# A change to a kernel

A Trainium2 kernel in raw Bass. Each change is traced through the code before it is run; then its result is given, and at the end why.

## The inputs

From the reference program:

~~~python
kernel_name = 'mk_decoder_postln_d1_seqx_r4_331bc4'
~~~

The reference program's inputs, by name, type and shape:

~~~text
x: float32 [16, 112, 1024]
ctx_4096: float32 [16, 375, 1024]
L0_attn_Wqkv: float32 [1024, 768]
L0_attn_bqkv: float32 [768]
L0_attn_Wo: float32 [256, 1024]
L0_attn_bo: float32 [1024]
L0_xattn_Wq: float32 [1024, 1024]
L0_xattn_bq: float32 [1024]
L0_xattn_Wk: float32 [1024, 1024]
L0_xattn_bk: float32 [1024]
L0_ffn_gate_qweight: int32 [128, 2752]
L0_ffn_gate_scales: float32 [8, 2752]
L0_ffn_gate_qzeros: int32 [8, 344]
L0_ffn_gate_g_idx: int32 [1024]
L0_ffn_up_qweight: int32 [128, 2752]
L0_ffn_up_scales: float32 [8, 2752]
L0_ffn_up_qzeros: int32 [8, 344]
L0_ffn_up_g_idx: int32 [1024]
L0_ffn_down_qweight: int32 [344, 1024]
L0_ffn_down_scales: float32 [21, 1024]
L0_ffn_down_qzeros: int32 [21, 128]
L0_ffn_down_g_idx: int32 [2752]
~~~

## The kernel

This version passes the check below. Parts that the changes do not touch are left out, as marked.

~~~python
from contextlib import ExitStack
import numpy as np
import concourse.bass as bass
from concourse import mybir
F32 = mybir.dt.float32
F16 = mybir.dt.float16
BF16 = mybir.dt.bfloat16
I32 = mybir.dt.int32
U32 = mybir.dt.uint32
ALU = mybir.AluOpType
ACT = mybir.ActivationFunctionType
AX = mybir.AxisListType
RMAX = bass.bass_isa.ReduceOp.max
P = 128
EPS = 1e-5
PASSES = ((0, 0), (0, 1), (1, 0))
def decoder_layer(nc, t_in, out):
    x_d, ctx_d = t_in["x"], t_in["ctx_4096"]
    NB, S, D = x_d.shape
    CTX = ctx_d.shape[1]
# ... lines 21 to 24 left out
    KC = D // P
    HC = HD // P
    GB = 4
    NG = NB // GB
    TG = GB * S
    NT = NB * S
    NI = -(-FF // P)
    FP = NI * P
# ... lines 33 to 35 left out
    CP = [min(P, CTX - c * P) for c in range(-(-CTX // P))]
    CC = len(CP)
    XS = 1024.0
# ... lines 39 to 43 left out
    assert NG == 4 and NB % GB == 0 and TG <= 512 and D == 2 * HALF and NI % 2 == 0 and TT % 2 == 0 and KC == 8 and LASTC == P // 2
    assert 4 * GU == 32 and 3 * GD <= 64 and GD <= 32 and FF // 8 * GU == 64 * QZ and GU * FF % P == 0 and FF % 64 == 0
    x1_d = nc.dram_tensor("x1_scratch", (NT, D), F32).ap()
    x2_d = nc.dram_tensor("x2_scratch", (NT, D), F32).ap()
    x1p_d = nc.dram_tensor("x1_parts_scratch", (NT, 2 * D), F16).ap()
    wd_d = nc.dram_tensor("down_weights_scratch", (NI - 2, P, 2 * D), F16).ap()
    h_d = nc.dram_tensor("h_scratch", (TT, P, NI, 2, P), F16).ap()
# ... lines 51 to 54 left out
    with ExitStack() as ctx:
# ... lines 56 to 60 left out
        arena = sb("arena", [P, ARENA // 4], F32)
        def carve(byte, shape, dt):
            size = {F32: 4, I32: 4, U32: 4, F16: 2, BF16: 2}[dt]
            n = int(np.prod(shape)) * size
            assert byte % 4 == 0 and n % 4 == 0 and byte + n <= ARENA, (byte, n)
            v = arena[:, byte // 4:(byte + n) // 4]
            if dt is not F32:
                v = v.bitcast(dt)
            if len(shape) == 2:
                v = v.rearrange("p (a b) -> p a b", b=shape[1])
            elif len(shape) == 3:
                v = v.rearrange("p (a b c) -> p a b c", b=shape[1], c=shape[2])
            elif len(shape) == 4:
                v = v.rearrange("p (a b c d) -> p a b c d", b=shape[1], c=shape[2], d=shape[3])
            return v
        at_x2t = 0
        at_tab = at_x2t + KC * NT * 4
        at_rest = at_tab + 4 * 2 * D + 2 * FP + 2 * 2 * D
        at_xs = at_rest
        at_xt = at_xs + 2 * D * 4
        at_yo = at_xt + KC * TG * 4
        at_gt = at_yo + 2 * D * 4
        at_m = at_gt + KC * TG * 4
        at_ctx = at_m + KC * D * 4
        at_ctxt = at_ctx + 3 * CC * D * 4
        CTXP = CC * P
        at_pt3 = at_ctxt + KC * CTXP * 4
        at_ub = at_pt3 + CC * S * 4
        x2t = carve(at_x2t, [2, KC, NT], F16)
        wk = carve(at_x2t, [KC, D], F32)
        wkp = carve(at_x2t + 8 * D, [KC, 2, D], F16)
        unread = carve(at_x2t + KC * D * 4, [2, D], F32)
        wq = [carve(at_xs + i * KC * P * 4, [KC, P], F32) for i in range(2)]
        wqx = [carve(at_xt + i * KC * P * 4, [2, KC, P], F16) for i in range(2)]
        sel = [carve(at_tab + m * 4 * P, [2, P], BF16) for m in range(2)]
        tabc = [carve(at_tab + 8 * P + s * 8 * P, [2, 2 * P], BF16) for s in range(2)]
        selc = carve(at_tab + 24 * P, [P], BF16)
        tab_d = carve(at_tab + 28 * P, [D], BF16)
        xr3 = carve(at_tab + 28 * P + 2 * D, [2, D], F32)
        g_f = carve(at_tab + 28 * P + 10 * D, [2 * S], F32)
        x1p = carve(at_tab + 28 * P + 2 * D, [2, 2, D], F16)
        assert at_tab + 28 * P + 10 * D + 8 * S <= at_rest
        yo = carve(at_yo, [2, D], F32)
        xtp = carve(at_xt, [2, KC, TG], F16)
        gtp = carve(at_gt, [2, KC, TG], F16)
        acc_u = carve(at_xt + 2 * KC * P * 4, [D], F32)
        assert at_xt + 2 * KC * P * 4 + 4 * D <= at_yo
        part = carve(at_ctxt + 8 * D, [D], F32)
        assert 12 * D <= KC * CTXP * 4
# ... lines 110 to 113 left out
        otp = carve(at_gt + (2 * HC + 2) * TG * 4, [2, HC, TG], F16)
        m32 = carve(at_m - 8 * D, [KC, D], F32)
        mp = carve(at_m, [KC, 2, D], F16)
        wqkv = carve(at_m - 2 * 3 * HD * 4, [KC, 3 * HD], F32)
        wqp = carve(at_m, [KC, 2, 3 * HD], F16)
        wo = carve(at_xs, [HC, D], F32)
        wop = carve(at_m + KC * 3 * HD * 4, [HC, 2, D], F16)
        xs = carve(at_ctx, [GB, D], F32)
        v_sb = carve(at_ctx + GB * D * 4, [GB, HD], F32)
# ... lines 123 to 133 stand in the diff
        at_tmp = at_ctx + (GB + 2) * D * 4 + HD * 4
        idx_b = carve(at_tmp, [2, D], BF16)
        idx_w = carve(at_tmp + 4 * D, [FF], BF16)
        assert at_tmp + 4 * D + 2 * FF <= at_ctxt
        at_low = at_x2t + (KC * D + 2 * KC * P) * 4
        flat = [t_in[f"L0_ffn_{m}_scales"].shape[0] * t_in[f"L0_ffn_{m}_scales"].shape[1] // P
                for m in ("gate", "up", "down")]
        NFL = sum(flat)
        at_fl = [sum(flat[:m]) for m in range(4)]
# ... lines 143 to 145 left out
        qz = [carve(at_low + 10 * NFL + 4 * sum(NZ[:m]), [NZ[m]], U32) for m in range(2)]
        at_zi = at_low + 10 * NFL + 4 * sum(NZ)
        z_int = [carve(at_zi + 32 * sum(NZ[:m]), [8 * NZ[m]], U32) for m in range(2)]
        at_zb = at_zi + 32 * sum(NZ)
        z_bf = [carve(at_zb + 16 * sum(NZ[:m]), [8 * NZ[m]], BF16) for m in range(2)]
        at_ix = at_zb + 16 * sum(NZ)
        NX = (2 * KC, FF // 64)
        x_int = [carve(at_ix + 8 * sum(NX[:m]), [NX[m]], I32) for m in range(2)]
        x_neg = [carve(at_ix + 8 * sum(NX[:m]) + 4 * NX[m], [NX[m]], F32) for m in range(2)]
        at_xb = at_ix + 8 * sum(NX)
        x_bf = [carve(at_xb, [NX[0]], BF16), carve(at_xb + 2 * NX[0], [NX[1] + 1], BF16)]
        sel_w = carve(at_xb + 2 * sum(NX) + 2, [FP], BF16)
        assert at_xb + 2 * sum(NX) + 2 + 2 * FP <= at_tab
        SUMS = KC * NT * 4
        xsum = [carve(at_rest + i * SUMS // 2, [2, KC, NF], F16) for i in range(2)]
        at_f = at_rest + SUMS
        wgu = [None, None]
        wgu[0] = carve(at_f, [4 * OPS, 2, P], F16)
        at_f += OPS * 8 * P * 2
        wf32 = carve(at_f, [OPS * HALF], F32)
# ... lines 166 to 173 stand in the diff
        at_f += NT * 4
        wgu[1] = carve(at_f, [4 * OPS, 2, P], F16)
        at_spare = at_f + 8 * D
        at_f += OPS * 8 * P * 2
        wds = [carve(at_f + i * 4 * D, [2, D], F16) for i in range(2)]
# ... lines 179 to 184 left out
        assert at_f + 6 * TG * 4 <= ARENA and at_f + 2 * TG * 4 <= ARENA - 4 * D
        at_pair = at_tab + 28 * P + 2 * D
        xab = [carve(at_pair + i * 4 * D, [D], F32) for i in range(2)]
        tsum = [wf32[:, 4 * HALF:4 * HALF + D], carve(ARENA - 4 * D, [D], F32)]
        xabp = [carve(at_spare, [2, D], F16), carve(at_pair + 8 * D, [2, D], F16)]
        assert at_pair + 12 * D <= at_rest
        NWT = 14
        wdt = [carve(at_rest + (1 - k) * SUMS // 2, [NWT // 2, 2, D], F16) for k in range(2)]
        wdb = carve(at_x2t + 16 * D, [NI - 2 - NWT, 2, D], F16)
        assert NWT * 4 * D <= SUMS and 16 * D + (NI - 2 - NWT) * 4 * D <= at_tab
# ... lines 195 to 200 left out
        ht = [carve(at, [NI, 2, P], F16) for at in (at_pair, at_rest + SUMS)]
        assert NI * 4 * P <= at_rest - at_pair and NI * 4 * P <= OPS * 8 * P * 2
# ... lines 203 to 217 left out
        amx, amr, pw, fac = col("amx", 3), col("amr", 3), col("pw", 4), col("fac", 3)
# ... lines 219 to 225 left out
        cmx, cm1, pwc = col("cmx", CC + 1), col("cm1"), col("pwc")
        fc, il, ia = col("fc", GB), col("il", GB), col("ia", GB)
# ... lines 228 to 234 left out
        assert used[0] <= 224, used[0]
# ... lines 236 to 242 left out
        s_w0 = sem("wqkv_low_chunks_in"); s_w1 = sem("wqkv_high_chunks_in"); s_wo = sem("wo_in")
# ... lines 244 to 250 left out
        s_wol = sem("wo_lo_ready")
# ... lines 252 to 256 left out
        s_ch = sem("ctx_hi_ready"); s_cl = sem("ctx_lo_ready"); s_cm = sem("ctx_max_ready")
        s_cr = sem("ctx_max_rows_in_psum"); s_cs = sem("ctx_max_step"); s_cf = sem("ctx_factor_step"); s_ixo = sem("safe_indices_out")
        s_sc = sem("down_selection_in"); s_selo = sem("down_selection_out")
        s_ub = sem("u_rows_in_psum"); s_pv = sem("bqbk_parts"); s_pu = sem("bqWk_parts"); s_uc = sem("Wqbk_parts")
# ... lines 261 to 274 left out
        s_tin = [sem(f"table_input{i}_in") for i in range(3)]; s_t = sem("table_step"); s_amx = sem("scale_max_all")
        s_tabo = sem("tables_out")
        s_cx = [sem(f"ctx_chunk{c}_in") for c in range(CC)]
        s_ct = [sem(f"ctxT_slot{i}_in") for i in range(2)]; s_due = sem("ctxT_due")
# ... lines 279 to 289 left out
        s_z = sem("no_low_part"); s_wh = sem("weights_hi_ready"); s_wl = sem("weights_lo_ready")
        s_uo = sem("last_up_copied"); s_gp = sem("gate_in_psum"); s_up = sem("up_in_psum")
        s_si = sem("silu_ready"); s_hf = sem("h_f32_ready"); s_hh = sem("h_hi_ready"); s_hl = sem("h_lo_ready")
        s_ho = [sem(f"h_out{i}") for i in range(2)]
        s_ht = [sem(f"hT_in{i}") for i in range(2)]; s_h0 = sem("hT_of_tile0_in")
# ... lines 295 to 300 stand in the diff
        s_wkl, KL0 = s_wpl, KC
        s_wqs, QS0 = s_xm, NG
        s_wqh, QH0 = s_xr1, NG
        s_wql, QL0 = s_wol, HC
        s_pr, PR0 = s_qk, 2 * HC * NG
# ... lines 306 to 317 left out
        def rows(ap, n):
            return ap[bass.ds(n * S, S), :]
        x_rows = x_d.rearrange("b s d -> (b s) d")
        NLN = 2 * NB
        NGATHER = 3 * NI - 1
        def down_no(i):
            if isinstance(i, int) and i >= NI - 2:
                return NGATHER - NI + i
# ... lines 326 to 339 stand in the diff
            return psum[:, 0:2048] if known(q, 2) else psum[:, 2048:4096]
        def mixed_banks(s, b):
            return [bk[(2 * s + 3 * b + k) % 4][:, 0:TG] for k in range(4)]
        NPAIR = NB // 2
# ... lines 344 to 349 left out
        T = {}
        @block.vector
        def _(dve):
            for i in range(2):
                dve.sem_inc(s_yout[i], 16)
                dve.sem_inc(s_x1o[i], 16)
                dve.sem_inc(s_ho[i], 32)
                dve.sem_inc(s_fin[i], 16)
            dve.sem_inc(s_hf, 2)
            dve.sem_inc(s_hl, 1)
            dve.sem_inc(s_hh, 1)
            def norm_stats(y, k, summed, first):
# ... lines 362 to 366 left out
                dve.sem_inc(s_seen, 1)
# ... lines 368 to 384 left out
            def x_max(g):
                for b in range(GB):
                    dve.wait_ge(s_xs[b], 16 * g + 16)
                dve.tensor_reduce(xmx[0:S, :], xs[0:S, :, :].rearrange("p b d -> p (b d)"), AX.X, ALU.max,
                                  apply_absolute_value=True).then_inc(s_xm, 1)
            def x_factor(g):
                k = [0]
                def step(ins):
                    ins.then_inc(s_xf1, 1)
# ... lines 394 to 396 left out
                if known(g, 1):
                    w_step(dve.tensor_reduce(xmr, bk[4][:, 0:P], AX.X, ALU.max))
# ... lines 399 to 402 left out
            def group_factors(g):
                k = [0]
                def step(ins):
                    ins.then_inc(s_gf, 1)
# ... lines 407 to 413 left out
            def self_attention(g, more, beside=()):
# ... lines 415 to 423 left out
                dve.tensor_reduce(mx1[0:S, :], bk[2][0:S, 0:TG].rearrange("p (b k) -> p b k", b=GB), AX.X,
# ... lines 425 to 472 left out
            def step(ins):
                ins.then_inc(s_t, 1)
                steps[0] += 1
                dve.wait_ge(s_t, steps[0])
            def table_rows():
                dve.wait_ge(s_tin[0], 144)
                for m in range(3):
                    step(dve.tensor_reduce(amx[:, m:m + 1], s_all[:, at_fl[m]:at_fl[m + 1]], AX.X, ALU.max,
                                           apply_absolute_value=True))
                T["amx"] = steps[0]
# ... lines 483 to 487 left out
                T["idx"] = steps[0]
            def row_numbers():
# ... lines 490 to 510 left out
                for j in range(8):
                    step(dve.memset(four[:, j:j + 1].bitcast(U32), 15 << (4 * j)))
            def table_parts():
                dve.wait_ge(s_amx, 1)
                step(dve.tensor_scalar(amr, amr, 1e-15, None, ALU.max))
                step(dve.tensor_tensor(ghu, amr[:, 0:1], amr[:, 1:2], ALU.mult))
                step(dve.tensor_scalar(pw[:, 0:3].bitcast(I32), amr.bitcast(I32), 0x7F800000, None, ALU.bitwise_and))
# ... lines 518 to 539 left out
                for s in range(2):
                    step(dve.memset(tabc[s].rearrange("p a b -> p (a b)").bitcast(U32), 0))
                step(dve.memset(tab_d.bitcast(U32), 0))
                T["parts"] = steps[0]
            def select():
# ... lines 545 to 551 left out
                T["sel"] = steps[0]
            w_steps = [0]
            def w_step(ins):
                ins.then_inc(s_wf1, 1)
# ... lines 556 to 562 left out
            def wo_split():
                dve.wait_ge(s_wo, 16)
                dve.tensor_reduce(wmx[:, 2:3], wo.rearrange("p c n -> p (c n)"), AX.X, ALU.max,
# ... lines 566 to 574 left out
            def w_max(h):
                dve.wait_ge((s_w0, s_w1)[h], 16)
                dve.tensor_reduce(wmx[:, h:h + 1], wqkv[:, h * KC // 2:(h + 1) * KC // 2, :].rearrange("p c f -> p (c f)"),
                                  AX.X, ALU.max, apply_absolute_value=True).then_inc(s_wm, 1)
            def weight_factors():
                dve.wait_ge(s_wb, WB0 + 2 * KC)
                for m in range(2):
                    w_step(dve.tensor_reduce(wbm[:, m:m + 1], wsum[:, m * KC:(m + 1) * KC], AX.X, ALU.max))
                T["wbm"] = w_steps[0]
# ... lines 584 to 590 left out
                T["fwb"] = w_steps[0]
            w_step(dve.memset(xmx, 0.0))
            w_step(dve.memset(xmb, 0.0))
            for b in range(GB):
                dve.wait_ge(s_xs[b], 16)
                w_step(dve.tensor_reduce(xmb[0:S, b:b + 1], xs[0:S, b, :], AX.X, ALU.max, apply_absolute_value=True))
            dve.tensor_reduce(xmx, xmb, AX.X, ALU.max).then_inc(s_xm, 1)
# ... lines 598 to 603 left out
            w_step(dve.tensor_reduce(wmr[:, 0:1], bk[5][:, 0:2 * P], AX.X, ALU.max))
            w_step(dve.tensor_scalar(pww[:, 0:1], wmr[:, 0:1], LOW1, None, ALU.max))
            w_factor(0)
            T["fw"] = w_steps[0]
# ... lines 608 to 616 left out
            w_step(dve.tensor_reduce(abv, vb_b, AX.X, ALU.max, apply_absolute_value=True))
            T["fwo"] = w_steps[0] + 4
# ... lines 619 to 629 left out
            def softmax_in(n, b):
                dve.wait_ge(s_re, n + 1)
                dve.tensor_scalar(rr[0:S, b:b + 1], rr[0:S, b:b + 1], c0[0:S, :], D ** -0.5, ALU.add,
                                  ALU.mult).then_inc(s_rb, 1)
                dve.wait_ge(s_l, n + 1)
                dve.wait_ge(s_rb, n + 1)
                dve.tensor_scalar(sp_[0:S, 0:CTX], bk[5][0:S, 0:CTX], il[0:S, b:b + 1], rr[0:S, b:b + 1],
# ... lines 637 to 645 stand in the diff
                    dve.wait_ge(s_cs, n + 1)
                    dve.tensor_reduce(cm1, cmx, AX.X, ALU.max).then_inc(s_cm, 1)
            def context_largest(n):
                dve.wait_ge(s_cr, n + 1)
                dve.tensor_reduce(pwc, rows_of_max[0 if known(n, 2) else 1], AX.X, ALU.max).then_inc(s_cf, 1)
            def context_factor(n, b, undo=True):
                k = [1]
                def step(ins):
                    ins.then_inc(s_cf, 1)
# ... lines 655 to 657 left out
                step(dve.tensor_scalar(pwc.bitcast(I32), pwc.bitcast(I32), 0x7F800000, None, ALU.bitwise_and))
                if undo:
                    dve.tensor_scalar(il[:, b:b + 1], pwc, ig, None, ALU.mult)
                dve.tensor_scalar(ia[:, b:b + 1], pwc, 2.0 ** -14 / XS, None, ALU.mult)
                step(dve.reciprocal(fc[:, b:b + 1], pwc))
# ... lines 663 to 669 stand in the diff
                for c in range(CC):
                    ins = dve.scalar_tensor_tensor(pt3[0:CP[c], 1, c, :], bk[4][0:CP[c], c * P:c * P + S], XS,
                                                   pt3[0:CP[c], 0, c, :], ALU.mult, ALU.subtract)
                ins.then_inc(s_pl, 1)
            def masked(q, kind, s, e):
                if kind < 2:
                    w = wf32[:, kind * D:(kind + 1) * D]
                    dve.wait_ge(s_qw[s], 32 * (e + 1))
                    if not isinstance(q, int) or q >= 2:
                        dve.wait_ge(s_wh, q - 1)
                        dve.wait_ge(s_wl, q - 1)
                    words = qw_first if known(q, 2) else qw[s]
                    dve.tensor_tensor(w.bitcast(U32).rearrange("p (j n) -> p j n", j=8),
                                      words[kind].unsqueeze(1).to_broadcast([P, 8, P]),
                                      four.bitcast(U32).unsqueeze(2).to_broadcast([P, 8, P]),
                                      ALU.bitwise_and).then_inc(s_dq, 1)
                else:
                    w = wbuf_d
                    dve.wait_ge(s_qd, 16 * (NI + 1) if is_last(e) else 16 * (e + 1))
                    dve.tensor_scalar(w.bitcast(U32), w.bitcast(U32), nib.bitcast(U32), 15,
                                      ALU.logical_shift_right, ALU.bitwise_and).then_inc(s_dq, 1)
            def scaled(q, kind, done=None):
# ... lines 692 to 699 left out
                dve.tensor_tensor(w, w.bitcast(U32), zeros, ALU.subtract).then_inc(s_dq, 1)
# ... lines 701 to 749 left out
            def cross_attention(g, more):
                for b, n, has in batches(g, more):
                    if not known(n, 1):
                        normalise(n - 1, (b + 3) % GB, n + 1 if has(1) else None)
                        if has(1):
                            context_lo(n + 1, (b + 1) % GB, 1)
                    softmax_in(n, b)
# ... lines 757 to 769 stand in the diff
                        hidden(0, 0)
                    add_attended(n, b)
                    if known(n, NB) and n == NB - 2:
                        dequant(1, 1, 0, 0)
                    if has(2):
# ... lines 775 to 777 left out
            def factor_step(ins):
                ins.then_inc(s_fs, 1)
                k[0] += 1
                dve.wait_ge(s_fs, k[0])
            def largest_of_m(lo, hi, to):
                dve.wait_ge(s_me, 2 + hi)
                factor_step(dve.tensor_reduce(mgp[:, to:to + 1], m32[:, lo:hi, :].rearrange("p a b -> p (a b)"), AX.X,
                                              ALU.max, apply_absolute_value=True))
            x1_lo(NB - 1, GB - 1)
            dve.memset(cxp[0][96:P, CC - 1, :, :], 0.0)
# ... lines 788 to 794 stand in the diff
            dve.memset(cxp[1][96:P, CC - 1, :, :], 0.0)
            context_largest(0)
            context_factor(0, 0, False)
            largest_of_m(0, 5, 0)
# ... lines 799 to 805 stand in the diff
            dve.tensor_reduce(mag[:, 0:1], mgp, AX.X, ALU.max).then_inc(s_mm, 1)
            dve.wait_ge(s_v2e, 1)
            dve.tensor_reduce(mag[:, 1:2], v2, AX.X, ALU.max, apply_absolute_value=True).then_inc(s_mm, 1)
            dve.wait_ge(s_mf, 1)
            factor_step(dve.tensor_scalar(magr[:, 0:1], magr[:, 0:1], LOW, None, ALU.max))
# ... lines 811 to 818 left out
            T["fm"], T["g"] = FM, k[0]
# ... lines 820 to 827 left out
            for c in range(CC):
# ... lines 829 to 967 left out
        def _(pool):
            pool.memset(ident[:], 1.0).then_inc(s_cc, 1)
            pool.memset(mhalf, -0.5).then_inc(s_const, 1)
            pool.iota(rowid.bitcast(I32), pattern=[[0, 1]], base=0, channel_multiplier=1).then_inc(s_const, 1)
            pool.memset(ones[:], 1.0).then_inc(s_const, 1)
            pool.wait_ge(s_cc, 1)
            pool.affine_select(out=ident[:], in_=ident[:], compare_op=ALU.is_equal, fill=0.0, base=0,
# ... lines 975 to 978 left out
            def x_largest(g):
                pool.wait_ge(s_xm, g + 1)
                pool.sem_inc(s_seen2, 1)
                pool.partition_all_reduce(xmr, xmx, P, RMAX).then_inc(s_xr1, 1)
# ... lines 983 to 985 left out
            def bq_wk(lo, hi):
                for c in range(lo, hi):
                    pool.tensor_tensor(part, wk[:, c, :], bqc[:, c:c + 1].to_broadcast([P, D]), ALU.mult).then_inc(s_pu, 1)
                    pool.wait_ge(s_pu, 2 * c + 1)
                    pool.tensor_tensor(acc_v, acc_v, part, ALU.add).then_inc(s_pu, 1)
                    pool.wait_ge(s_pu, 2 * c + 2)
# ... lines 992 to 994 left out
            def wq_lo(m, i):
                pool.wait_ge(s_wqh, QH0 + m + 1)
                pool.tensor_tensor(wqx[i][:, 1], wq[i], wqx[i][:, 0], ALU.subtract).then_inc(s_wql, 1)
            def wq_bk(m, i):
                pool.wait_ge(s_wqs, QS0 + m + 1)
                pool.tensor_tensor(part.rearrange("p (c x) -> p c x", c=KC), wq[i],
                                   bkc.unsqueeze(2).to_broadcast([P, KC, P]), ALU.mult).then_inc(s_uc, 1)
                for k, w in enumerate((D // 2, D // 4, D // 8)):
                    pool.wait_ge(s_uc, 4 * m + k + 1)
                    to = part[:, 0:w] if w > P else acc_u[:, bass.ds(m * P, P)]
# ... lines 1005 to 1024 stand in the diff
            pool.partition_all_reduce(wmr[:, 2:3], wmx[:, 2:3], P, RMAX).then_inc(s_wr, 1)
# ... lines 1026 to 1034 stand in the diff
            for k, w in enumerate((KC // 2, KC // 4, KC // 8)):
# ... lines 1036 to 1050 stand in the diff
            with pool.Fori(2, KC // 2) as e:
                for i in range(2):
                    wq_lo(2 * e + i, i)
                    wq_bk(2 * e + i, i)
            def g_lo(k, y, q):
# ... lines 1056 to 1058 left out
            def x2_lo(n):
                pool.wait_ge(s_hi, n + 1)
                pool.tensor_tensor(x2p[0:S, 1, :], x2f[0:S, :], x2p[0:S, 0, :], ALU.subtract).then_inc(s_lo, 1)
# ... lines 1062 to 1065 left out
            def low_part(q, s, kind, sums=False):
                pool.wait_ge(s_wh, q + 1)
                if kind == 2:
                    ins = pool.tensor_tensor(wds[s][:, 1, :], wbuf_d, wds[s][:, 0, :], ALU.subtract)
                elif sums:
                    low_of_operands(s, 4, OPS)
                    ins = low_of_operands(s, 2, 4)
                else:
                    ins = low_of_operands(s, 2 * kind, 2 * kind + 2)
                ins.then_inc(s_wl, 1)
            def cross_attention(g, more):
                for b, n, has in batches(g, more):
                    if not known(n, 1):
                        inverse_std(NB + n - 1, S)
                    if has(2):
# ... lines 1081 to 1086 left out
                    if has(2):
# ... lines 1088 to 1091 left out
            pool.partition_all_reduce(magr, mag, P, RMAX).then_inc(s_mf, 1)
# ... lines 1093 to 1151 left out
        def _(act):
            act.sem_inc(s_me, 2)
            def x_hi(g, places):
                for k in places:
                    act.wait_ge(s_xt, KC * g + k + 1)
                    act.activation(xtp[:, 0, KC - 1 - k, :], bk[xt_bank[k % 4]][:, 0:TG], ACT.Identity, scale=fx).then_inc(s_xh, 1)
            def x1_hi(n, b, filled):
                act.wait_ge(s_n, n + 1)
                act.wait_ge(s_x1o[b % 2], 16 * filled)
                act.activation(x1p[0:S, b % 2, 0, :], yo[0:S, b % 2, :], ACT.Identity, scale=XS).then_inc(s_x1h, 1)
            wq_v = t_in["L0_xattn_Wq"].rearrange("(p c) x -> p c x", c=KC)
            def load_wq(m, i):
                act.dma_start(wq[i], wq_v[:, :, bass.ds(m * P, P)]).then_inc(s_wq[i], 16)
# ... lines 1165 to 1181 left out
            def wk_hi(c):
                act.activation(wk[:, c, :], wk[:, c, :], ACT.Identity, scale=fwb[:, 0:1]).then_inc(s_wks, 1)
# ... lines 1184 to 1186 left out
                act.activation(wkp[:, c, 0, :], wk[:, c, :], ACT.Identity).then_inc(s_wkh, 1)
            def wq_hi(m, i, fills):
                act.wait_ge(s_wq[i], 16 * fills)
                act.activation(wq[i], wq[i], ACT.Identity, scale=fwb[:, 1:2]).then_inc(s_wqs, 1)
                act.wait_ge(s_wqs, QS0 + m + 1)
                act.activation(wqx[i][:, 0], wq[i], ACT.Identity).then_inc(s_wqh, 1)
            def m_chunk(e, i, more):
                m = 2 * e + i
                if more:
                    act.wait_ge(s_uc, 4 * m + 1)
                    act.wait_ge(s_wql, QL0 + m + 1)
                    load_wq(m + 2, i)
                act.wait_ge(s_m, m + 1)
                act.activation(m32[:, bass.ds(m, 1), :].rearrange("p a b -> p (a b)"),
                               psum[:, i * 1024:(i + 1) * 1024], ACT.Identity, scale=im).then_inc(s_me, 1)
                if more:
                    wq_hi(m + 2, i, KC // 2 + e + 2)
            def self_attention(g, more):
                act.wait_ge(s_gf, 5 * g + 5)
                for f in range(2 * HC):
                    act.wait_ge(s_qk, 2 * HC * g + f + 1)
                    act.activation(qkt[:, f, :], bk[2 + f % 2][:, 0:TG], ACT.Identity, scale=kq,
# ... lines 1209 to 1211 left out
                    if not more and f == 2:
                        act.wait_ge(s_wf1, T["fwb"])
# ... lines 1214 to 1221 left out
                if known(g, 1):
                    act.wait_ge(s_wf1, T["fwo"])
                    for c in range(HC):
                        act.activation(wop[:, c, 0, :], wo[:, c, :], ACT.Identity, scale=fww[:, 1:2]).then_inc(s_woh, 1)
# ... lines 1226 to 1237 left out
                for c in range(HC):
                    act.wait_ge(s_o, HC * g + c + 1)
                    act.activation(otp[:, 0, c, :], bk[3 - c][:, 0:TG], ACT.Identity, scale=fo).then_inc(s_oh, 1)
# ... lines 1241 to 1248 left out
                    sizes_of_wq(4 * g - 2)
                else:
                    wk_hi(0)
                    act.wait_ge(s_v, 2 * NG)
                    for i in range(2):
# ... lines 1254 to 1261 stand in the diff
            for k in range(KC):
                c = KC - 1 - k
                if k >= 2:
                    act.wait_ge(s_wpl, k - 1)
                act.activation(wqp[:, c, 0, :], wqkv[:, c, :], ACT.Identity, scale=fww[:, 0:1]).then_inc(s_wph, 1)
# ... lines 1267 to 1270 left out
            def g_out(k, y, q):
                act.wait_ge(s_g, k + 1)
                act.activation(gtp[:, 0, y, q * 2 * S:(q + 1) * 2 * S], bk[2 + y % 2][:, 0:2 * S], ACT.Identity,
                               scale=kg, bias=v2s[:, y:y + 1])
                if not known(k, 1):
                    act.wait_ge(s_gl, k)
                act.activation(g_f, bk[2 + y % 2][:, 0:2 * S], ACT.Identity, scale=kg,
                               bias=v2s[:, y:y + 1]).then_inc(s_ge, 1)
# ... lines 1279 to 1285 stand in the diff
                if not known(n, 1):
                    act.wait_ge(s_lo, n)
                act.activation(x2f[0:S, :].rearrange("p (c q) -> p c q", c=KC),
                               yo[0:S, b % 2, :].rearrange("p (q c) -> p c q", c=KC), ACT.Identity,
                               scale=XF).then_inc(s_x2f, 1)
# ... lines 1291 to 1293 left out
                act.activation(x2p[0:S, 0, :], x2f[0:S, :], ACT.Identity).then_inc(s_hi, 1)
            def probs_hi(n):
                act.wait_ge(s_pt3, n + 1)
                for c in range(CC):
                    ins = act.activation(pt3[0:CP[c], 0, c, :], bk[4][0:CP[c], c * P:c * P + S], ACT.Identity, scale=XS)
                ins.then_inc(s_ph, 1)
            def high_of_operands(s, lo, hi):
                return act.activation(wgu[s][:, lo * 4:hi * 4, 0, :],
                                      wf32[:, lo * HALF:hi * HALF].rearrange("p (c n) -> p c n", n=P), ACT.Identity)
            def high_part(q, s, kind, stored=None):
                act.wait_ge(s_wf, q + 1)
                if kind == 2:
                    if stored is not None:
                        act.wait_ge(s_wds[s], WS0 + 16 * stored)
                    act.activation(wds[s][:, 0, :], wbuf_d, ACT.Identity).then_inc(s_wh, 1)
                else:
                    high_of_operands(s, 2 * kind, 2 * kind + 2).then_inc(s_wh, 1)
            def hidden_hi(i, p):
# ... lines 1312 to 1316 left out
                act.activation(h_st[0:n, 0, t * TG:(t + 1) * TG], h_f[0:n, :], ACT.Identity).then_inc(s_hh, 1)
            def hidden(i, t):
# ... lines 1319 to 1323 left out
                if joint:
                    act.activation(up_c[0:n, :], bk[t % 2][P - n:P, 0:TG], ACT.Identity).then_inc(s_uo, 1)
                hidden_hi(i, t)
            def cross_attention(g, more):
                for b, n, has in batches(g, more):
# ... lines 1329 to 1331 left out
                    if has(2):
                        g_out(KC + 4 * n + 1, 4 * (b % 2) + 1, 1 - b // 2)
                    probs_hi(n)
                    if has(2):
# ... lines 1336 to 1343 left out
                    if has(2):
                        g_out(KC + 4 * n + 3, 4 * (b % 2) + 3, 1 - b // 2)
                        act.wait_ge(s_at, 2 * n + 2)
                        for c in range(CC):
                            context_hi(n + 2, (b + 2) % GB, c)
                    if has(3):
                        d = (b + 1) % GB
                        g_out(KC + 4 * n + 4, 4 * (d % 2), 1 - d // 2)
            with act.Fori(1, KC // 2 - 1) as e:
                for i in range(2):
                    m_chunk(e, i, True)
            m_chunk(KC // 2 - 1, 0, False)
            for c in range(CC):
                context_hi(0, 0, c)
            m_chunk(KC // 2 - 1, 1, False)
            act.wait_ge(s_v2, 1)
            act.activation(v2, bk[6][:, 0:KC], ACT.Identity)
            act.activation(c0[0:S, :], bk[6][0:S, KC:KC + 1], ACT.Identity).then_inc(s_v2e, 1)
            act.wait_ge(s_fs, T["fm"])
            act.wait_ge(s_me, KC + 2)
            for c in reversed(range(KC)):
                if c < KC - 2:
                    act.wait_ge(s_ml, KC - 2 - c)
                act.activation(mp[:, c, 0, :], m32[:, c, :], ACT.Identity, scale=fm).then_inc(s_mh, 1)
            act.wait_ge(s_fs, T["g"])
            act.wait_ge(s_tabo, 16 * 12)
            act.wait_ge(s_selo, 16)
            for y in range(KC):
                g_out(y, y, 0)
                if y == 0:
                    act.wait_ge(s_t, T["sel"])
                if y < CC:
# ... lines 1376 to 1383 left out
            def sum_hi(p):
                for i in (1, 0):
# ... lines 1386 to 1388 left out
                    act.activation(xabp[i][0:S, 0, :], tsum[i][0:S, :], ACT.Identity, scale=XF).then_inc(s_th, 1)
# ... lines 1390 to 1422 left out
            def first_copied(i, v, b, bank):
                act.wait_ge(s_pr, PR0 + 7 * v + 1)
                act.wait_ge(s_hf, 4 * i + 2 * b)
                act.activation(g_a[b], bank[0], ACT.Identity).then_inc(s_cp, 1)
# ... lines 1427 to 1458 left out
        def _(pe):
# ... lines 1460 to 1548 left out
            def m_chunk(e, i):
                pe.wait_ge(s_wql, QL0 + 2 * e + i + 1)
                pe.wait_ge(s_me, 2 * e + i + 1)
                for h in range(2):
                    mm = product(bk[2 * i + h], [(wqx[i][:, w, c, :], wkp[:, c, a, h * HALF:(h + 1) * HALF])
                                                 for c in range(KC) for w, a in PASSES])
                mm.then_inc(s_m, 1)
# ... lines 1556 to 1559 left out
            with pe.Fori(0, KC // 2 - 1) as e:
                for i in range(2):
                    m_chunk(e, i)
            largest_of_context(0)
            for i in range(2):
                m_chunk(KC // 2 - 1, i)
# ... lines 1566 to 1572 left out
            pe.wait_ge(s_uc, 4 * KC)
# ... lines 1574 to 1584 left out
            def logits(n, b):
                pe.wait_ge(s_ct[b % 2], 16 * CC * (n // 2 + 1))
                if b % 2 == 0:
                    pe.wait_ge(s_gl, KC + 4 * n)
                product(bk[5][0:S, 0:CTX], [(gtp[:, w, c, b * S:(b + 1) * S], cxt[b % 2][:, a, c, 0:CTX])
                                            for c in range(KC) for w, a in PASSES]).then_inc(s_l, 1)
            def probs_t(n):
# ... lines 1592 to 1594 left out
                for r in range(CC):
                    mm = pe.transpose(bk[4][0:CP[r], r * P:r * P + S], sp_[0:S, r * P:r * P + CP[r]],
                                      ident[0:S, 0:S])
                mm.then_inc(s_pt3, 1)
            def attended(n, b):
# ... lines 1600 to 1605 left out
                for h in range(2):
                    product(bk[6 + h][0:S, :], [(pt3[0:CP[r], w, r, :], cxp[b % 2][0:CP[r], r, a, h * HALF:(h + 1) * HALF])
                                                for r in range(CC) for w, a in PASSES]).then_inc(s_at, 1)
            def free_banks(q):
                if not isinstance(q, int) or q > 0:
# ... lines 1611 to 1634 left out
            def cross_attention(n):
# ... lines 1636 to 1647 left out
                if n == NB - 2:
                    pe.wait_ge(s_t, T["sel"])
# ... lines 1650 to 1680 left out
            def gather_down(q, i):
                pe.wait_ge(s_sc, 16 * (i + 1))
                free_banks(q)
                for h in range(2):
                    for k, base in enumerate((2048, 3072)):
                        rows_ = slice(64 * k, 64 * k + 64)
                        mm = pe.matmul(psum[:, base + h * HALF:base + (h + 1) * HALF], selc[rows_, :],
# ... lines 1688 to 1707 left out
            WEIGHTS = dict(G1=0, G2=1, S3=2, U2=3, S1=4, S2=5, S4=6)
# ... lines 1709 to 1715 left out
            def seventh(out, s, weights, rows_, b):
                at = 4 * WEIGHTS[weights]
                product(out, [(wgu[s][:, at + c, w, :], rows_operand(rows_, a, c, b))
# ... lines 1719 to 1806 left out
        def _(sp):
# ... lines 1808 to 1810 left out
            for h, landed in enumerate((s_w0, s_w1)):
# ... lines 1812 to 1816 left out
            for m, name in enumerate(("gate", "up", "down")):
                sp.dma_start(s_all[:, at_fl[m]:at_fl[m + 1]], t_in[f"L0_ffn_{name}_scales"].rearrange(
                    "g n -> (g n)").rearrange("(p c) -> p c", p=P)).then_inc(s_tin[0], 16)
                zeros = t_in[f"L0_ffn_{name}_qzeros"].rearrange("g n -> (g n)").bitcast(U32)
# ... lines 1821 to 1860 left out
            sp.wait_ge(s_t, T["idx"])
# ... lines 1862 to 1871 left out
            sp.dma_start(idx_w, idx_d[2 * D:].partition_broadcast(P)).then_inc(s_tin[1], 16)
            self_attention(NG - 1, False, False)
            for i in range(2):
                sp.wait_ge(s_yout[i], 16 * (NB // 2 + 1))
# ... lines 1876 to 1895 stand in the diff
                for m in range(2):
                    sp.dma_start(tabr_d[m, k * GU:(k + 1) * GU, :].rearrange("g n -> (g n)").rearrange("(p c) -> p c", p=P),
                                 parts[:, k, at_fl[m]:at_fl[m + 1]]).then_inc(s_tabo, 16)
                sp.dma_start(dtab_d[k * GD:(k + 1) * GD, :].rearrange("g n -> (g n)").rearrange("(p c) -> p c", p=P),
# ... lines 1900 to 1905 left out
            sp.wait_ge(s_t, T["sel"])
# ... lines 1907 to 1910 left out
            for i in range(2):
                sp.wait_ge(s_x1o[i], 16 * (NB // 2 + 1))
            for n in range(2):
                load_residual(n, n)
# ... lines 1915 to 1921 stand in the diff
            sp.wait_ge(s_selo, 16)
            load_x1t(0)
            sp.wait_ge(s_ub, 1)
            for c in range(CC):
# ... lines 1926 to 1931 left out
            def load_x2t(n):
                sp.wait_ge(s_lo, n + 1)
                sp.dma_start_transpose(x2t.rearrange("p l k t -> p (l k) t")[:, :, bass.ds(n * S, S)],
                                       x2p[0:S, :, :].rearrange("p l d -> p (l d)")).then_inc(s_x2t, 16)
            def load_chunk(i, s, w):
                for m, name in enumerate(("gate", "up")):
                    to = qw[s][m][:, 0:w] if w == P else qw[s][0][:, m * w:(m + 1) * w]
                    if known(i, 1):
                        to = qw_first[m]
                    sp.dma_start(to, t_in[f"L0_ffn_{name}_qweight"][:, bass.ds(i * P, w)].bitcast(
                        U32)).then_inc(s_qw[s], 16)
                for r in range(4):
                    for lo, hi in ((0, 3 * GU), (3 * GU, 4 * GU)):
                        at = 0 if lo == 0 else P
                        sp.dma_start(tabc[s][32 * r + lo:32 * r + hi, :, at:at + w],
                                     tabr_d[:, lo:hi, bass.ds(i * P, w)].rearrange("m g c -> g m c")).then_inc(s_tc[s], 16)
            def cross_attention(g, more):
                for b, n, has in batches(g, more):
# ... lines 1950 to 1959 stand in the diff
                        if not known(n, 1):
# ... lines 1961 to 1966 stand in the diff
                    if not has(1):
                        sp.wait_ge(s_l, NB)
                        load_chunk(1, 1, P)
                    if not known(n, 1):
                        load_x2t(n - 1)
                    if has(2):
# ... lines 1973 to 1980 left out
            def load_down(i, w):
                rows8 = t_in["L0_ffn_down_qweight"][bass.ds(i * (P // 8), w // 8), :]
                for at in range(0, P, w):
                    sp.dma_start(wbuf_d.bitcast(I32)[at:at + w, :], rows8.unsqueeze(1).to_broadcast([w // 8, 8, D])
                                 ).then_inc(s_qd, 16)
                sp.dma_start(selc, seld_d[bass.ds(i, 1)].rearrange("o q c -> q (o c)")).then_inc(s_sc, 16)
# ... lines 1987 to 1989 left out
            def store_wd(i, s):
                sp.dma_start(wd_d[bass.ds(i, 1)].rearrange("o p x -> p (o x)"),
# ... lines 1992 to 2009 left out
            def store_h(i, u):
                half = slice(u * TT // 2, (u + 1) * TT // 2)
                for l in range(2):
                    of = h_st[:, l, u * NT // 2:(u + 1) * NT // 2].rearrange("p (t c) -> p t c", c=P)
                    to = h_d[half, :, bass.ds(i, 1), l, :].rearrange("t p o c -> p t (o c)")
# ... lines 2015 to 2050 left out
            def mixed_chunk(i, s, w_next):
# ... lines 2052 to 2055 left out
                sp.sem_inc(s_due, 1)
# ... lines 2057 to 2060 left out
                for u, p in ((1, 2), (0, 3)):
                    sp.wait_ge(s_hh, 4 * i + p + 2)
                    sp.wait_ge(s_hl, 4 * i + p + 2)
                    sp.sem_inc(s_due, 1)
# ... lines 2065 to 2089 left out
            def load_tile(tile, s):
                most = (2 * NI - 1) * P
                sp.dma_start(ht[s].rearrange("p i l c -> p (i l c)")[:, 0:most],
                             h_d[bass.ds(tile, 1)].rearrange("o p i l c -> p (o i l c)")[:, 0:most]).then_inc(s_ht[s], 16)
            def load_x2(tile, s):
                sp.dma_start(xf[s], x2_d[bass.ds(tile * P, P), :]).then_inc(s_xf[s], 16)
# ... lines 2096 to 2099 left out
            def down_tile(tile, s, more):
# ... lines 2101 to 2106 left out
                sp.dma_start(out_rows[bass.ds(tile * P, P), :], yf[s]).then_inc(s_fin[s], 16)
# ... lines 2108 to 2132 left out
~~~

## The check

Each version is built for the chip and then run in the instruction-level simulator with its race detector on. The run must end, and the outputs must be finite and agree with the reference within bounds. A version can fail by a data race, a semaphore race, a deadlock, NaN or inf, wrong values, a read of memory that it has not written, or a refusal by the build. The simulator fills memory that was never written with NaN and refuses most reads of bytes that still belong to an earlier tile. The race detector takes semaphore waits and drains, with what follows from them, as order. Queue order serves between TensorE's matmuls and transposes, except in the row-tile case below; on another engine it does not order a compute instruction's write after an earlier compute instruction's read, whatever the distance. It also counts as data races, when nothing orders them, two engines on one PSUM bank and 32-partition quadrant, reads included; two matmuls from different row tiles of one tiling mode into one bank and quadrant; and two Pool instructions in which different Q7 cores both read or both write the same 16 partitions, the cores being counted from each operand's start partition. A wait on an engine's compute instruction covers its earlier compute instructions. Most reads of SBUF or PSUM bytes last written under another tensor's name are refused, padding included.

## Change 1, to the kernel above

~~~diff
--- before.py
+++ after.py
@@ -123,11 +123,14 @@
         bo_b = carve(at_ctx + (GB + 1) * D * 4, [D], F32)
         vb_b = carve(at_ctx + (GB + 2) * D * 4, [HD], F32)
         xr = carve(at_ctxt, [2, D], F32)
-        x2p = carve(at_xs, [2, D], F16)
-        x2f = carve(at_xs + 4 * D, [D], F32)
-        cx = carve(at_ctx, [CC, D], F32)
+        SPARE = at_tab + 28 * P + 10 * D + 8 * S
+        over = SPARE + 4 * D - at_rest
+        assert 0 <= over and over % 32 == 0
+        x2p = carve(at_xs + over, [2, D], F16)
+        x2f = carve(at_xs + over + 4 * D, [D], F32)
+        cx = [carve(at_ctx + c * 4 * D, [D], F32) for c in range(CC)] + [carve(SPARE, [D], F32)]
         cxp = [carve(at_ctx + (1 + i) * CC * D * 4, [CC, 2, D], F16) for i in range(2)]
-        cxt = [carve(at, [2, KC, CTXP], F16) for at in (at_ctxt, at_xt)]
+        cxt = [carve(at, [2, KC, CTXP], F16) for at in (at_ctxt, at_xt + over)]
         x1t = x2t
         pt3 = carve(at_pt3, [2, CC, S], F16)
         u_b = carve(at_ub, [D], F32)
@@ -166,8 +169,8 @@
         at_f += OPS * HALF * 4
         qw = [[carve(at_f + (s * 2 + m) * 4 * P, [P], U32) for m in range(2)] for s in range(2)]
         at_f += 16 * P
-        qw_first = [carve(at_xt + KC * CTXP * 4 + m * 4 * P, [P], U32) for m in range(2)]
-        assert at_xt + KC * CTXP * 4 + 8 * P <= at_yo
+        qw_first = [carve(at_xt + over + KC * CTXP * 4 + m * 4 * P, [P], U32) for m in range(2)]
+        assert at_xt + over + KC * CTXP * 4 + 8 * P <= at_yo
         wbuf_d = carve(at_f, [D], F32)
         at_f += 4 * D
         h_st = carve(at_f, [2, NT], F16)
@@ -295,6 +298,7 @@
         s_xf = [sem(f"x2_in{i}") for i in range(2)]
         s_d = sem("down_in_psum"); s_y5 = sem("sum5_ready"); s_n5 = sem("rows5_normalised")
         s_fin = [sem(f"final_out{i}") for i in range(2)]
+        s_cx = s_cx + [s_w0]
         s_wb, WB0 = s_wr, 3
         s_wks, KS0 = s_wph, KC
         s_wkh, KH0 = s_wm, 3
@@ -326,14 +330,18 @@
             return 3 * i + 4
         def is_last(i):
             return isinstance(i, int) and i == NI - 1
-        def chunk_in(n, c):
-            return (32 if c == CC - 1 else 16) * (n + 1)
+        def chunk_in(n, b, c):
+            at = CC * b + c
+            return (0, 0, 0, 16)[at % 4] + 16 * (n - b) + sum(32 if k % CC == CC - 1 else 16
+                                                              for k in range(at % 4, at + 1, 4))
         def known(n, limit):
             return isinstance(n, int) and n < limit
         def batches(g, has):
             for b in range(GB):
                 n = g * GB + b
                 yield b, n, (lambda k, b=b: has or b + k < GB)
+        def chunk_of(b, c):
+            return cx[(CC * b + c) % 4]
         def mixed(i):
             return not isinstance(i, int) or NP <= i < NI - 1
         def strips_of(q):
@@ -637,9 +645,9 @@
                                   ALU.mult, ALU.add).then_inc(s_le, 1)
                 dve.wait_ge(s_le, n + 1)
                 dve.tensor_reduce(nm3[0:S, :], sp_[0:S, 0:CTX], AX.X, ALU.max, negate=True).then_inc(s_lm, 1)
-            def context_max(n, c):
-                dve.wait_ge(s_cx[c], chunk_in(n, c))
-                ins = dve.tensor_reduce(cmx[0:CP[c], c:c + 1], cx[0:CP[c], c, :], AX.X, ALU.max,
+            def context_max(n, b, c):
+                dve.wait_ge(s_cx[(CC * b + c) % 4], chunk_in(n, b, c))
+                ins = dve.tensor_reduce(cmx[0:CP[c], c:c + 1], chunk_of(b, c)[0:CP[c], :], AX.X, ALU.max,
                                         apply_absolute_value=True)
                 if c == CC - 1:
                     ins.then_inc(s_cs, 1)
@@ -663,7 +671,7 @@
                 step(dve.tensor_scalar(fc[:, b:b + 1], fc[:, b:b + 1], 2.0 ** 14, None, ALU.mult))
             def context_lo(n, b, c):
                 dve.wait_ge(s_ch, CC * n + c + 1)
-                dve.scalar_tensor_tensor(cxp[b % 2][0:CP[c], c, 1, :], cx[0:CP[c], c, :], fc[0:CP[c], b:b + 1],
+                dve.scalar_tensor_tensor(cxp[b % 2][0:CP[c], c, 1, :], chunk_of(b, c)[0:CP[c], :], fc[0:CP[c], b:b + 1],
                                          cxp[b % 2][0:CP[c], c, 0, :], ALU.mult, ALU.subtract).then_inc(s_cl, 1)
             def probs_lo(n):
                 dve.wait_ge(s_ph, n + 1)
@@ -757,13 +765,13 @@
                     if has(1) and not known(n, 1):
                         context_lo(n + 1, (b + 1) % GB, 2)
                     if has(2):
-                        context_max(n + 2, 0)
+                        context_max(n + 2, (b + 2) % GB, 0)
                     if has(1):
                         row_term(n + 1, (b + 1) % GB)
                     probs_lo(n)
                     if has(2):
-                        context_max(n + 2, 1)
-                        context_max(n + 2, 2)
+                        context_max(n + 2, (b + 2) % GB, 1)
+                        context_max(n + 2, (b + 2) % GB, 2)
                     if known(n, NB) and n == NB - 2:
                         dequant(0, 0, 0, 0)
                     if known(n, NB) and n == NB - 1:
@@ -788,7 +796,7 @@
             factor_step(dve.memset(cmx, 0.0))
             factor_step(dve.memset(cmx[:, CC:], LOW))
             for c in range(CC):
-                context_max(0, c)
+                context_max(0, 0, c)
             row_numbers()
             table_parts()
             select()
@@ -799,7 +807,7 @@
             for c in range(CC):
                 context_lo(0, 0, c)
             for c in range(CC):
-                context_max(1, c)
+                context_max(1, 1, c)
             largest_of_m(5, 7, 1)
             context_largest(1)
             largest_of_m(7, 8, 2)
@@ -1005,20 +1013,24 @@
                     pool.tensor_tensor(to, part[:, 0:w], part[:, w:2 * w], ALU.add).then_inc(s_uc, 1)
                 pool.wait_ge(s_uc, 4 * m + 4)
             def self_attention(g, more, largest=True):
+                if g == 2:
+                    bq_wk(KC // 2, 3 * KC // 4)
                 if more and largest:
                     x_largest(g + 1)
-                if known(g, 3) and g > 0:
-                    bq_wk((g - 1) * KC // 2, g * KC // 2)
+                if g == 1:
+                    bq_wk(KC // 4, KC // 2)
+                if g == 2:
+                    bq_wk(3 * KC // 4, KC)
                 for b in range(GB):
                     if b + 1 < GB:
                         add_bo(g, b + 1)
                     elif more:
                         add_bo(g + 1, 0)
                     inverse_std(g * GB + b, S)
-                    if not more and 1 <= b < GB - 1:
-                        wq_bk(b - 1, b - 1)
+                    if not more and b < 2:
+                        wq_lo(b, b)
                     if not more and b == GB - 2:
-                        wq_lo(2, 0)
+                        wq_bk(0, 0)
             pool.wait_ge(s_const, 4)
             pool.partition_all_reduce(unused, mhalf, P, RMAX).then_inc(s_seen2, 1)
             pool.wait_ge(s_wm, 3)
@@ -1026,9 +1038,6 @@
             pool.wait_ge(s_bo, 16)
             add_bo(0, 0)
             self_attention(0, True)
-            x_largest(2)
-            pool.wait_ge(s_t, T["amx"])
-            pool.partition_all_reduce(amr, amx, P, RMAX).then_inc(s_amx, 1)
             pool.wait_ge(s_wk, 48)
             pool.memset(acc_v, 0.0).then_inc(s_pv, 1)
             pool.tensor_tensor(pc, bqc, bkc, ALU.mult).then_inc(s_pv, 1)
@@ -1036,15 +1045,19 @@
                 pool.wait_ge(s_pv, k + 2)
                 pool.tensor_tensor(pc[:, 0:w], pc[:, 0:w], pc[:, w:2 * w], ALU.add).then_inc(s_pv, 1)
             pool.wait_ge(s_pv, 5)
+            bq_wk(0, KC // 4)
+            x_largest(2)
+            pool.wait_ge(s_t, T["amx"])
+            pool.partition_all_reduce(amr, amx, P, RMAX).then_inc(s_amx, 1)
             self_attention(1, True, False)
             self_attention(2, True)
             pool.wait_ge(s_wf1, T["wbm"])
             pool.partition_all_reduce(wbr, wbm, P, RMAX).then_inc(s_wb, 1)
             for c in reversed(range(KC)):
                 wk_lo(c)
-            for i in range(2):
-                wq_lo(i, i)
             self_attention(NG - 1, False)
+            wq_lo(2, 0)
+            wq_bk(1, 1)
             wq_bk(2, 0)
             wq_lo(3, 1)
             wq_bk(3, 1)
@@ -1254,8 +1267,8 @@
                         wq_hi(i, i, KC // 2 + 1)
                 for b in range(GB - 2 if more else GB):
                     x1_hi(g * GB + b, b, 2 * g + b // 2 + 1)
-                    if not more and b % 2 == 0:
-                        m_chunk(0, b // 2, True)
+                    if not more and b >= 2:
+                        m_chunk(0, b - 2, True)
             act.wait_ge(s_xf1, 4)
             x_hi(0, range(KC))
             act.wait_ge(s_wf1, T["fw"])
@@ -1279,7 +1292,7 @@
             def context_hi(n, b, c):
                 if c == 0:
                     act.wait_ge(s_cf, 4 * n + 4)
-                act.activation(cxp[b % 2][0:CP[c], c, 0, :], cx[0:CP[c], c, :], ACT.Identity,
+                act.activation(cxp[b % 2][0:CP[c], c, 0, :], chunk_of(b, c)[0:CP[c], :], ACT.Identity,
                                scale=fc[0:CP[c], b:b + 1]).then_inc(s_ch, 1)
             def x2_hi(n, b):
                 act.wait_ge(s_n, NB + n + 1)
@@ -1876,20 +1889,16 @@
             def load_residual(n, b):
                 sp.dma_start(xr3[0:S, b % 2, :], rows(x1_d, n)).then_inc(s_xr3[b % 2], 16)
             ctx_rows = ctx_d.rearrange("b s d -> (b s) d")
-            def load_ctx(n, c):
+            def load_ctx(n, b, c):
                 base = n * CTX + c * P
                 if c < CC - 1:
-                    sp.dma_start(cx[:, c, :], ctx_rows[bass.ds(base, P), :]).then_inc(s_cx[c], 16)
+                    sp.dma_start(chunk_of(b, c), ctx_rows[bass.ds(base, P), :]).then_inc(s_cx[(CC * b + c) % 4], 16)
                     return
                 even = CP[c] // 16 * 16
-                sp.dma_start(cx[0:even, c, :], ctx_rows[bass.ds(base, even), :]).then_inc(s_cx[c], 16)
-                sp.dma_start(cx[even:CP[c], c, :], ctx_rows[bass.ds(base + even, CP[c] - even), :]).then_inc(s_cx[c], 16)
-            def next_ctx(n):
-                for c in range(CC):
-                    if not (isinstance(n, int) and n == 0):
-                        sp.wait_ge(s_cl, CC * (n - 1) + c + 1)
-                    load_ctx(n, c)
-            next_ctx(0)
+                sp.dma_start(chunk_of(b, c)[0:even, :], ctx_rows[bass.ds(base, even), :]).then_inc(s_cx[(CC * b + c) % 4], 16)
+                sp.dma_start(chunk_of(b, c)[even:CP[c], :], ctx_rows[bass.ds(base + even, CP[c] - even), :]).then_inc(s_cx[(CC * b + c) % 4], 16)
+            for c in range(CC):
+                load_ctx(0, 0, c)
             store_parts(NB - 1, (NB - 1) % 2)
             sp.wait_ge(s_t, T["parts"])
             for k in range(3):
@@ -1915,7 +1924,12 @@
             def load_cxt(c, s):
                 sp.dma_start_transpose(cxt[s].rearrange("p l k t -> p (l k) t")[:, :, c * P:(c + 1) * P],
                                        cxp[s][:, c, :, :].rearrange("p l d -> p (l d)")).then_inc(s_ct[s], 16)
-            next_ctx(1)
+            sp.wait_ge(s_wql, QL0 + KC - 1)
+            sp.wait_ge(s_uc, 4 * (KC - 2) + 1)
+            load_ctx(1, 1, 0)
+            for c in range(1, CC):
+                sp.wait_ge(s_cl, c)
+                load_ctx(1, 1, c)
             sp.wait_ge(s_m, KC)
             sp.wait_ge(s_uc, 4 * KC)
             sp.wait_ge(s_pu, 2 * KC)
@@ -1950,10 +1964,9 @@
                     if known(n, NB) and n == NB - 2:
                         load_chunk(0, 0, P)
                     for c in range(CC):
-                        if has(1):
-                            sp.wait_ge(s_cl, CC * (n + 1) + c + 1)
                         if has(2):
-                            load_ctx(n + 2, c)
+                            sp.wait_ge(s_cl, CC * (n + 1) + c)
+                            load_ctx(n + 2, (b + 2) % GB, c)
                         if c == 0 and not known(n, 1):
                             store_x2(n - 1, (b + 1) % 2)
                     if has(1):
@@ -1961,6 +1974,8 @@
                             sp.wait_ge(s_l, n)
                         else:
                             sp.wait_ge(s_v, 2 * NG)
+                        sp.sem_inc(s_due, 1)
+                        sp.wait_ge(s_cl, CC * (n + 2))
                         sp.sem_inc(s_due, 1)
                         for c in range(CC):
                             load_cxt(c, (b + 1) % 2)
~~~

### Trace

1. The hunks in order.
- Carving: `cx` becomes four slots, with slot 3 at `SPARE`. `x2p`, `x2f` and `cxt[1]` move up by `over`.
- `qw_first` moves up by `over`.
- `s_cx` gains `s_w0`.
- `chunk_in(n, b, c)` and `chunk_of(b, c)` use a ring of four.
- DVE: `context_max` and its callers take `b`, and `context_lo` uses the ring.
- Pool: `bq_wk` is split into quarters, the `s_wk`/`pc` block moves ahead of `x_largest(2)`, and `wq_lo(0..1)` and `wq_bk(0..1)` move.
- ACT: `m_chunk(0, i)` moves to b = 2, 3, and `context_hi` uses the ring.
- SP: `next_ctx` is removed, there are new waits for batch 1 and inside the loop, and there is one more `s_due` increment.

2. Layout. KC == 8 gives D = 1024. `at_rest - at_tab` is 12D+2FP, and SPARE+4D is at_tab+3584+14D+8S, so over = 5632+8S-2FP. The standing assert `at_pair + 12 * D <= at_rest` gives 2FP >= 5632, so over <= 8S. `NWT * 4 * D <= SUMS` with NB = 16 gives 57344 <= 512S. With the need for TT even and TG <= 512, S is 112 or 128. For NI = 22, over is 896 or 1024, a multiple of 32. For NI = 24 it is 384 or 512. With CC = 3, CTXP = 384 and `cxt[1]` takes 12288 bytes. Then over+12288+1024 is at most 14208 against at_yo-at_xt = 128S = 14336 at S = 112, and 14336 against 16384 at S = 128. Both asserts hold. The 32-byte rule for the transpose destination in the Trainium skill's DMA page is kept, because `over` is a multiple of 32.

3. Does slot 3 overlap a neighbour? `g_f` ends exactly at 28P+10D+8S. `x2p` starts at at_xs+over, where slot 3 ends. `x2f` ends at at_xt+over, where `cxt[1]` begins. The tail of slot 3, `over` bytes, lies in `wq[0]`.

4. Is `wq[0]` finished when slot 3 is first written? The first user is chunk 3 (n=1, c=0). SP waits `s_wql >= QL0 + 7`. The order of `wq_lo` is 0,1,2,3,4,5,6,7, so the seventh is m=6, the last in `wq[0]`. It follows `s_wqh` of m=6, which covers both ACT instructions on that buffer. `s_uc >= 25` is the first product of `wq_bk(6, 0)`, its only read of `wq[0]`. PE reads `wqx`, not `wq`. This overlap is ordered.

5. Ring indices. The global chunk is G = 3n+c, and 3·4 chunks per group is a multiple of 4, so `(CC*b+c)%4` equals G%4. Each slot gets one chunk of each kind per group, adding 16+16+32 = 64 = 16·4, which matches `16*(n-b)`. By hand:
- n=0,c=2: slot 2, value 32.
- n=1,c=0: slot 3, 16+16 = 32.
- n=1,c=1: slot 0, 16+16 = 32.
- n=1,c=2: slot 1, 16+32 = 48.
- n=4,b=0,c=0: slot 0, 64+16 = 80.

In the callers `(b+2)%GB` keeps n-b a multiple of 4. For n=2, b=2 it is batch 4 with b=0.

6. `s_w0`: can two increments meet one wait? `w_max(0)` waits 16 for the weight DMA. The first chunk DMA on it is issued only after `s_wql`, which follows `s_wqh` on ACT, behind ACT's wait on `T["fwb"]`, behind DVE's weight maxima. The early wait is over by then. The Trainium skill's DMA page warns against two DMAs in flight on one semaphore. Chunk G+4 in a slot is issued only after chunk G was consumed, and the two pieces of a last chunk are awaited by their total.

7. Is each slot free before reload? Loading G needs `context_lo` of G-4, that is s_cl >= G-3. For n+2 this is 3n+6+c-3 = 3(n+1)+c, the printed value. For batch 1, c=1 waits 1 and c=2 waits 2. Right again. `context_lo` waits `s_ch`, so ACT's read is covered, and `context_max` is earlier on DVE. At n=13 the last load (15, c=2) is G=47, waiting 44, slot 3. Rows read are `0:CP[c]`, exactly the rows loaded, all under the arena's name.

8. Cross loop, SP against DVE. The old loop waited s_cl up to 3n+6 before the transposes. The new `sp.wait_ge(s_cl, CC * (n + 2))` is the same value. At n=14 it is 48, reached by `context_lo(15, ., 2)`. DVE's `context_max(n+2, ., 0)` needs a load behind 3n+3 and c=2 needs 3n+5, both reached, since `context_lo(n+1, ., 2)` precedes them. No cycle. No printed line waits on `s_due`, so the doubled increment disturbs no printed count.

9. Before the loop. DVE's `context_max(1, 1, 0)` now depends on s_wql 7 and s_uc 25. Those need ACT's `wq_hi(6)`, which needs s_m 5. PE's next block stands behind `largest_of_context(0)`, served by DVE's earlier `context_max(0, 0, c)`. Batch 1, c=1 needs `context_lo(0)`, which needs ACT's `context_hi(0)` after `m_chunk(3, 0)`. This terminates.

10. Pool and ACT in the last self attention. Pool: inverse_std(12), wq_lo(0), inverse_std(13), wq_lo(1), inverse_std(14), wq_bk(0), inverse_std(15), wq_lo(2), wq_bk(1). ACT: wq_hi(0), wq_hi(1), x1_hi 12..14, m_chunk(0,0), x1_hi(15), m_chunk(0,1). `m_chunk(0,0)` waits s_uc 1 from wq_bk(0), which Pool reaches without ACT beyond wq_hi(0). It then issues wq_hi(2), which releases wq_lo(2). `x1_hi(15)` needs inverse_std(15), placed before wq_lo(2). `m_chunk(0,1)` waits s_uc 5 from wq_bk(1), placed after wq_lo(2). No cycle. The writes of `wqx[i][:, 1]` still follow `s_wqh`, which follows `act.wait_ge(s_v, 2 * NG)`, so the old `xtp` is dead.

11. `bq_wk`: chunks run 0-1, 2-3, 4-5, 6-7, so the s_pu values 2c+1 and 2c+2 stay in sequence. `part` lies at at_ctxt+8D, above `xr`. The moved `pool.wait_ge(s_wk, 48)` now precedes `x_largest(2)`. The SP lines that load `wk` are left out, so a dependence of that load on `x_largest(2)` cannot be checked. No printed line shows one.

12. End of the ring. `wf32` overlaps the old slots 0 and 1. At n=14 DVE writes `wf32` by `dequant`. Slot 0 then held chunk 44, slot 1 chunk 45 and slot 2 chunk 46, each read no later than the former occupant (45, 46, 47). Chunk 47 sits in slot 3, later covered by `xabp[1]` and `xsum[0]`. `xabp[1]` is written from `tsum` in `sum_hi`, after the whole cross attention. `load_chunk(1, 1, P)` waits `s_l` of NB. The moved `qw_first` touches only bytes above `cxt[1]` and below `yo`.

13. Weighing. Counts, slot reuse and layout all close. The riskiest access is the DMA of chunk 3 into the bytes shared with `wq[0]`, closed by `sp.wait_ge(s_wql, QL0 + KC - 1)` with `sp.wait_ge(s_uc, 4 * (KC - 2) + 1)`. What remains is the unseen `wk` load behind the earlier `s_wk` wait. The forecast is a pass.

Verdict before the run: it passes the check (chance of passing: 82 in 100).

### Result

The version passed the check.

## Why change 1 passed

A near version failed with a data race:

~~~text
RaceCondition: Single-core race (core 0)
WRITE(arena) without proper synchronization with prior op READ(arena) which is Pool instruction #95, but this WRITE is only synchronized with Pool instructions through #94. The current op is SDMA packets on HWDGE queue of SP (qSPDynamicHW) engines 0,1,2,3,4,5,6,7,8,9,10,11,12,13,14,15 (#97 on engine 0).
Prior Instruction I-2901 :  PL TensorTensor wait:S[x_max_all]>=7 out=[dt.float16@arena_set+42752:[[103936, 128], [1, 1024]]] in=[dt.float32@arena_set+18816:[[51968, 128], [1, 1024]], dt.float16@arena_set+41728:[[103936, 128], [1, 1024]]] op=AluOpType.subtract  update:S[wo_lo_ready]++1
[cut]
~~~

From that version to this one:

~~~diff
--- before.py
+++ after.py
@@ -1900,5 +1900,4 @@
             for c in range(CC):
                 load_ctx(0, 0, c)
-            load_ctx(1, 1, 0)
             store_parts(NB - 1, (NB - 1) % 2)
             sp.wait_ge(s_t, T["parts"])
@@ -1926,4 +1925,7 @@
                 sp.dma_start_transpose(cxt[s].rearrange("p l k t -> p (l k) t")[:, :, c * P:(c + 1) * P],
                                        cxp[s][:, c, :, :].rearrange("p l d -> p (l d)")).then_inc(s_ct[s], 16)
+            sp.wait_ge(s_wql, QL0 + KC - 1)
+            sp.wait_ge(s_uc, 4 * (KC - 2) + 1)
+            load_ctx(1, 1, 0)
             for c in range(1, CC):
                 sp.wait_ge(s_cl, c)
~~~

The riskiest place is ring slot 3, `carve(SPARE, [D], F32)`. Its last `over` bytes lie in `wq[0]`, which starts at `at_xs`. Its first chunk is `load_ctx(1, 1, 0)`. This version issues it behind `sp.wait_ge(s_wql, QL0 + KC - 1)`, the seventh `wq_lo`, which is m=6 and the last in `wq[0]`. The second wait, `sp.wait_ge(s_uc, 4 * (KC - 2) + 1)`, asks for 25, the first product of `wq_bk(6, 0)`, the last Pool instruction that reads `wq[0]`.

The near version issued that load right after batch 0's chunks, without the two waits. The message names Pool #95: it waits `x_max_all` >= 7, which is `QH0 + m + 1` with QH0 = 4, so m=2, and it updates `wo_lo_ready`. That is `wq_lo(2, 0)` reading `wq[0]`: float32 element 18816 is byte 75264. The SP write is ordered only through #94. The message does not print its destination, so `load_ctx(1, 1, 0)` is the likely writer; it is the only DMA that moved.

The deciding rule is the check's: waits and drains, with what follows from them, give the order, and a DMA write needs one that covers another engine's earlier read. The message confirms it.

On a chip. No chip run of this version is shown, and a pass in the simulator leaves that open.

The trace in hindsight. The forecast was right. Step 4 decided it, with step 3 finding the overlap: `wq_lo` m=6 is the seventh, and 4·6+1 = 25 covers the first product of `wq_bk(6, 0)`. One detail of step 10 is false: Pool reaches `wq_bk(0, 0)` only after `wq_lo(1, 1)`, which waits `s_wqh` for m=1, so it needs ACT's `wq_hi(1)` as well as `wq_hi(0)`. ACT issues both, and the `x1_hi` 12 that DVE needs on the way to inverse_std(14), before `m_chunk(0, 0)`, so the step's conclusion of no cycle stands. The printed addresses fit S = 112 and 2FP = 5632, so `over` is 896, one of step 2's cases. The pass settles, for the simulator, the doubt in step 11 about the left-out `wk` load behind the earlier `s_wk` wait, and that in step 8 whether a left-out line waits on `s_due`. Step 12 rested partly on left-out lines: the value of OPS and the body of `dequant`.

To carry over. When a DMA ring gains a slot that overlaps a buffer still being refilled and read by other engines, find the last read of that buffer on each engine. Then check that the slot's first load waits for a count that cannot be reached before those last reads are done.
